# A change to a kernel

A Trainium2 kernel in raw Bass. Each change is traced through the code before it is run; then its result is given, and at the end why.

## The inputs

From the reference program:

~~~python
kernel_name = 'mk_flamingo_gated_d2_seqx_r4_71dd19'
~~~

The reference program's inputs, by name, type and shape:

~~~text
x: float32 [32, 256, 256]
ctx_1024: float32 [32, 256, 256]
g_xattn: float32 [2]
g_ffn: float32 [2]
L0_xattn_wq: float32 [256, 256]
L0_xattn_wk: float32 [256, 256]
L0_xattn_wv: float32 [256, 256]
L0_xattn_wo: float32 [256, 256]
L0_ffn_fast_b: float32 [16, 16]
L0_ffn_w_fc: float32 [1024, 256]
L0_ffn_w_proj: float32 [256, 1024]
L0_ffn_u: float32 [1024, 16]
L0_ffn_v: float32 [16, 256]
L0_ffn_gate: float32 []
L1_ffn_w1: float32 [1024, 256]
L1_ffn_b1: float32 [1024]
L1_ffn_w2: float32 [256, 1024]
L1_ffn_b2: float32 [256]
~~~

## The kernel

This version passes the check below. Parts that the changes do not touch are left out, as marked.

~~~python
from contextlib import ExitStack
import numpy as np
import concourse.bass as bass
from concourse import mybir
F32 = mybir.dt.float32
BF16 = mybir.dt.bfloat16
I32 = mybir.dt.int32
ALU = mybir.AluOpType
ACT = mybir.ActivationFunctionType
AX = mybir.AxisListType
P = 128
NB, S, D = 32, 256, 256
NH, DH = 16, 16
# ... lines 14 to 16 left out
C = D // P
# ... lines 18 to 25 left out
NPAIR = 8
Q_PARTS = [0, 1, 0, 1, 2, 0]
K_PARTS = [0, 0, 1, 1, 0, 2]
MAXROW = DH * len(Q_PARTS)
ROWS = 16
NCH = S // ROWS
class Batch:
# ... lines 33 to 35 left out
    def off(self, k):
        k += self.p
        return Batch(self.half + k // 2, k % 2)
# ... lines 39 to 62 left out
def moments(v, ch, src, w, slot):
    for t in range(T):
        ch.tick(v.bn_stats(w["st"][:, T * slot + t, :], src[:, t, :]))
    ch.hold()
    ch.tick_event()
    for t in range(T):
        ch.tick(v.bn_aggr(w["mv"][:, T * slot + t, :], w["st"][:, T * slot + t, :]))
# ... lines 70 to 80 left out
def attention_phase(nc, io, scr):
    with ExitStack() as ctx:
# ... lines 83 to 100 left out
        qp, kp = sb("qp", [P, 3, C, S], BF16), sb("kp", [P, 3, C, S], BF16)
        qr, kr = sb("qr", [P, C, S]), sb("kr", [P, C, S])
        qst = [sb(f"qst{p}", [P, NH, S], BF16) for p in range(2)]
        kst = [sb(f"kst{p}", [P, NH, S], BF16) for p in range(2)]
# ... lines 105 to 108 left out
        osb, on = sb("osb", [P, NG, S]), sb("on", [P, NG, S])
        rc = sb("rc", [P, NG, S])
        x1 = [sb(f"x1_{p}", [P, T, D]) for p in range(2)]
        xh2, x2T = sb("xh2", [P, T, D]), sb("x2T", [P, C, S])
        rl = sb("rl", [P, 2, 2, S])
        r2 = sb("r2", [P, FT, S])
        x2 = sb("x2", [P, T, D])
        yn, yT, ysq = sb("yn", [P, T, D]), sb("yT", [P, C, S]), sb("ysq", [P, C, S])
        bbs, dt_, dd = sb("bbs", [P, S]), sb("dt_", [P, T, S]), sb("dd", [P, T, S])
        aa = [sb(f"aa{p}", [P, T]) for p in range(2)]
        aaD = [sb(f"aaD{p}", [P, T]) for p in range(2)]
        junk = sb("junk", [P, D])
        wk_ = {"st": sb("ln_st", [P, 3 * T, 6]), "mv": sb("ln_mv", [P, 3 * T, 2]), "v": sb("ln_v", [P, 3 * T]),
               "y": sb("ln_y", [P, 3 * T]), "a": sb("ln_a", [P, 3 * T])}
        setup_weights(nc, io, dict(wqT=wqT, wkT=wkT, wvT=wvT, woT=woT, wfcT=wfcT, wprT=wprT, ident=ident,
                                   ones=ones, sel=sel, gates=gates, vw=vw, qst=qst, kst=kst))
        sc = [ctx.enter_context(nc.psum_tensor(f"sc{r}", [P, 4, S], F32)) for r in range(2)]
        oacc = ctx.enter_context(nc.psum_tensor("oacc", [P, 2, S], F32))
        wb = [ctx.enter_context(nc.psum_tensor(f"wb{r}", [P, 2, S], F32)) for r in range(3)]
        names = ["xhat_t", "ctx_t", "q_mm", "k_mm", "v_mm", "max_t", "sum_bc", "wo_mm", "xh2_t",
                 "fc_mm", "pr_mm", "y_t", "bb_mm", "ab_mm", "s1_mm", "s2_mm", "av_mm",
                 "xT_cp", "cT_cp", "qh_cp", "kh_cp", "vw_cp", "x2T_cp", "relu", "expd", "o_cp", "yT_cp", "bb_cp",
                 "dist", "aa_half", "aa_sum",
                 "ln1", "q_rem", "k_rem", "maxed", "max_split", "recip", "normed", "x1_res", "ln2", "x2_res", "ln3",
                 "d_part",
                 "q_parts_mid", "k_parts_mid", "q_parts", "k_parts", "squared", "y_sq", "maxrow_zero", "cD_cp",
                 "q_out", "k_out", "max_in", "x2_out", "d_out", "vchain", "sp_tick", "pool_tick"]
        e = {n: sem(n) for n in names}
        x_in = [sem(f"x_in{p}") for p in range(2)]
        c_in = [sem(f"c_in{p}") for p in range(2)]
        xr_in = [sem(f"xr_in{p}") for p in range(2)]
# ... lines 140 to 146 stand in the diff
        def run(iteration, eng, chain=None):
            iteration(Batch(-1, 1))
            for n in range(3):
                iteration(Batch(n // 2, n % 2))
            before = chain.n if chain else 0
            iteration(Batch(1, 1))
            start = chain.n if chain else 0
            step = 2 * (start - before)
            with eng.Fori(2, NB // 2 - 1) as h:
                if chain:
                    chain.base = (h - 2) * step
                iteration(Batch(h, 0))
                iteration(Batch(h, 1))
            if chain:
                assert chain.n - start == step
                chain.base = (NB // 2 - 4) * step
            for n in range(NB - 2, NB + 2):
                iteration(Batch(n // 2, n % 2))
        def there(b):
            return not isinstance(b.n, int) or 0 <= b.n < NB
        @block.sync
        def _(sp):
            def w(s, count, most=NB):
                done(sp, s, count, most, e["sp_tick"])
            def load_x_ctx(b):
                w(e["ln1"], b.n - 1)
                sp.dma_start(xin[b.p][:], x_d[b.n].rearrange(tok, p=P)).then_inc(x_in[b.p], 16)
                w(e["ctx_t"], b.n - 1)
                w(e["aa_sum"], b.n - 1)
                sp.dma_start(cin[b.p][:], c_d[b.n].rearrange(tok, p=P)).then_inc(c_in[b.p], 16)
# ... lines 177 to 191 stand in the diff
                                     dram[part].rearrange("(h r) t -> r h t", r=DH)).then_inc(inn[b.p], 16)
            def max_rows(b):
                w(e["max_split"], b.n + 1)
                w(e["s1_mm"], NPAIR * (b.n + 1), NPAIR * NB)
                for part in range(2):
                    sp.dma_start(qst[b.p][MAXROW + part:MAXROW + part + 1, :, :].rearrange("o h (a t) -> o (h a) t", t=P),
                                 nsp[:, part:part + 1, :].rearrange("m o t -> m o t")).then_inc(e["max_in"], 16)
            def store_x2(b):
                w(e["x2_res"], b.n + 1)
                sp.dma_start(scr["x2"][b.n].rearrange(tok, p=P), x2[:]).then_inc(e["x2_out"], 16)
            def store_d(b):
                w(e["dist"], b.n + 1)
                sp.dma_start(scr["d"].rearrange("(t p) b s -> p t b s", p=P)[:, :, b.n, :], dd[:])\
                    .then_inc(e["d_out"], 16)
            load_x_ctx(Batch(0, 0))
            def iteration(i):
                if there(i.off(2)):
# ... lines 209 to 219 stand in the diff
            sp.wait_ge(e["x2_out"], 16 * NB)
            sp.wait_ge(e["d_out"], 16 * NB)
        @block.tensor
        def _(pe):
            def w(s, count, most=NB):
                done(pe, e[s] if isinstance(s, str) else s, count, most)
            def transposes(dst, src):
                for c in range(C):
                    for t in range(T):
                        last = pe.transpose(dst[:, c, t * P:t * P + P], src[:, t, c * P:c * P + P], ident[:])
# ... lines 230 to 241 stand in the diff
                    for c in range(C):
                        last = pe.matmul(wb[bank][:, m, :], wt[:, c, m * P:m * P + P], src[:, c, :],
                                         start=(c == 0), stop=(c == C - 1))
                last.then_inc(e[s], 1)
            def keys(b):
                w("cT_cp", b.n + 1)
                project(b, wkT, cT[b.p], 1, "k_mm")
            def queries(b):
                w("xT_cp", b.n + 1)
                project(b, wqT, xT, 0, "q_mm")
            def values_proj(b):
                w("kh_cp", b.n + 1), w("k_rem", b.n + 1)
                for t in range(T):
                    for c in range(C):
                        last = pe.matmul(wb[1][:, t, :], cT[b.p][:, c, t * P:t * P + P], wvT[:, c, :],
                                         start=(c == 0), stop=(c == C - 1))
                last.then_inc(e["v_mm"], 1)
            def sums(b, half):
                w("o_cp", NG * b.n + 2 * half + 2, NG * NB)
                w("x2_res", b.n - 1)
                w("recip", 2 * b.n + half, 2 * NB)
                for g in range(2):
                    last = pe.matmul(wb[2][:, g, :], sel[:], osb[:, 2 * half + g, :], start=True, stop=True)
# ... lines 265 to 272 stand in the diff
                                         start=(g == 0), stop=(g == NG - 1))
                last.then_inc(e["wo_mm"], 1)
            def scores1(b, c):
                if c < 2:
                    w("expd", NPAIR * b.n + c - 1, NPAIR * NB)
                else:
                    w("maxed", NPAIR * b.n + c - 1, NPAIR * NB)
                if c == 0:
                    w(q_in[b.p], 16 * NQ * (b.half + 1), 16 * NQ * NB)
                    w(k_in[b.p], 16 * NQ * (b.half + 1), 16 * NQ * NB)
                    w("maxrow_zero", b.n - 1)
                for u in range(4):
                    h, t = 2 * c + u // 2, u % 2
                    last = pe.matmul(sc[c % 2][:, u, :], qst[b.p][:, h, t * P:t * P + P], kst[b.p][:, h, :],
                                     start=True, stop=True)
                last.then_inc(e["s1_mm"], 1)
# ... lines 289 to 295 stand in the diff
                    w("maxed", NPAIR * b.n + NPAIR - 1 + c, NPAIR * NB)
                else:
                    w("expd", NPAIR * b.n + c - 1, NPAIR * NB)
                if c == 0:
                    w("max_in", 32 * (b.n + 1), 32 * NB)
                for u in range(4):
                    h, t = 2 * c + u // 2, u % 2
                    last = pe.matmul(sc[c % 2][:, u, :], kst[b.p][:, h, t * P:t * P + P], qst[b.p][:, h, :],
                                     start=True, stop=True)
                last.then_inc(e["s2_mm"], 1)
            def values(b, g):
                w("expd", NPAIR * b.n + 2 * g + 2, NPAIR * NB)
                if g == 0:
                    w("vw_cp", b.n + 1)
                w("o_cp", NG * b.n + g, NG * NB)
                for t in range(T):
                    for j in range(HPG):
                        last = pe.matmul(oacc[HW * j:HW * j + HW, g % 2, :], vw[b.p][:, t, HPG * g + j, :],
                                         pt[(2 * g + j // 2) % 4][:, 2 * (j % 2) + t, :],
                                         start=(t == 0), stop=(t == T - 1))
                last.then_inc(e["av_mm"], 1)
            def xh2_transposes(b):
                w("ln2", b.n + 1)
                w("x1_res", b.n + 1), w("vw_cp", b.n + 3)
                transposes(wb[1], xh2).then_inc(e["xh2_t"], 1)
            def fc(b, k):
# ... lines 322 to 335 stand in the diff
                        last = pe.matmul(wb[bank][:, j, :], wfcT[:, c, f * P:f * P + P], x2T[:, c, :],
                                         start=(c == 0), stop=(c == C - 1))
                last.then_inc(e["fc_mm"], 1)
            def proj(b, t):
                if t == 0:
                    w("relu", 4 * b.n + 3, 4 * NB)
                    w("squared", 4 * (b.n + 1), 4 * NB)
                for f in range(FT):
                    last = pe.matmul(wb[2][:, t, :], r2[:, f, t * P:t * P + P], wprT[:, f, :],
                                     start=(f == 0), stop=(f == FT - 1))
                if t == T - 1:
                    last.then_inc(e["pr_mm"], 1)
            def y_transposes(b):
                w("ln3", b.n + 1)
                w("qh_cp", b.n + 4), w("q_rem", b.n + 4)
                w("max_split", b.n + 3)
                transposes(wb[0], yn).then_inc(e["y_t"], 1)
            def row_norms(b):
                w("y_sq", b.n + 1)
                w("vw_cp", b.n + 4), w("x2T_cp", b.n + 2)
                for c in range(C):
                    last = pe.matmul(wb[1][:, 0, :], ones[:], ysq[:, c, :], start=(c == 0), stop=(c == C - 1))
                last.then_inc(e["bb_mm"], 1)
            def products(b):
                w("yT_cp", b.n + 1), w("cD_cp", b.n + 1)
                for t in range(T):
                    for c in range(C):
                        last = pe.matmul(wb[0][:, t, :], cD[b.p][:, c, t * P:t * P + P], yT[:, c, :],
                                         start=(c == 0), stop=(c == C - 1))
# ... lines 365 to 401 stand in the diff
                    values(i, NG - 1)
                if there(z):
                    xh2_transposes(z)
                if there(y):
                    products(y)
                    row_norms(y)
                if there(i):
                    sums(i, 1)
            run(iteration, pe)
        @block.scalar
        def _(act):
            def w(s, count, most=NB):
                done(act, e[s] if isinstance(s, str) else s, count, most)
            def copy_group(b, g):
                w("av_mm", NG * b.n + g + 1, NG * NB)
                w("normed", 2 * (b.n - 1) + g // 2 + 1, 2 * NB)
                act.activation(osb[:, g, :], oacc[:, g % 2, :], ACT.Copy).then_inc(e["o_cp"], 1)
            def xT_copy(b):
                w("xhat_t", b.n + 1), w("q_mm", b.n)
                act.activation(xT[:], wb[0][:], ACT.Copy).then_inc(e["xT_cp"], 1)
            def cT_copy(b):
                w("ctx_t", b.n + 1), w("cD_cp", b.n - 1), w("v_mm", b.n - 1)
                act.activation(cT[b.p][:], wb[1][:], ACT.Copy).then_inc(e["cT_cp"], 1)
            def kh_copy(b):
                w("k_mm", b.n + 1), w("k_out", 16 * b.n, 16 * NB)
                act.activation(kp[:, 0, :, :], wb[1][:], ACT.Copy).then_inc(e["kh_cp"], 1)
            def qh_copy(b):
                w("q_mm", b.n + 1), w("q_out", 16 * b.n, 16 * NB)
                act.activation(qp[:, 0, :, :], wb[0][:], ACT.Copy, scale=1.0 / 16).then_inc(e["qh_cp"], 1)
            def middle_part(b, rem, r, parts, s):
                w(rem, b.n + 1)
                act.activation(parts[:, 1, :, :], r[:], ACT.Copy).then_inc(e[s], 1)
            def values_copy(b):
                w("v_mm", b.n + 1), w("av_mm", NG * (b.n - 1), NG * NB)
                for t in range(T):
                    last = act.activation(vw[b.p][:, t, :, 0:DH], wb[1][:, t, :].rearrange("p (h m) -> p h m", m=DH),
                                          ACT.Copy)
                last.then_inc(e["vw_cp"], 1)
            def ctx_squares(b):
                w("cD_cp", b.n - 1)
                for t in range(T):
                    if t:
                        act.wait_ge(e["aa_half"], b.n + 1)
                    ins = act.activation(junk[:], cin[b.p][:, t, :], ACT.Square, accum_out=aa[b.p][:, t:t + 1])
                    ins.then_inc(e["aa_half"] if t == 0 else e["aa_sum"], 1)
            def xh2_copy(b):
                w("xh2_t", b.n + 1), w("fc_mm", 4 * b.n, 4 * NB)
                act.activation(x2T[:], wb[1][:], ACT.Copy).then_inc(e["x2T_cp"], 1)
            def relu(b, k):
                w("fc_mm", 4 * b.n + k + 1, 4 * NB)
                w("squared", 4 * b.n + k - 1, 4 * NB)
                act.activation(rl[:, k % 2], wb[FC_BANKS[k]][:], ACT.Relu).then_inc(e["relu"], 1)
            def exps(b, c):
                w("s2_mm", NPAIR * b.n + c + 1, NPAIR * NB)
                w("av_mm", NG * b.n + c // 2 - 1, NG * NB)
                act.activation(pt[c % 4][:], sc[c % 2][:], ACT.Exp).then_inc(e["expd"], 1)
            def yT_copy(b):
                w("y_t", b.n + 1), w("ab_mm", b.n), w("y_sq", b.n)
                act.activation(yT[:], wb[0][:], ACT.Copy).then_inc(e["yT_cp"], 1)
            def bb_copy(b):
                w("bb_mm", b.n + 1), w("d_part", b.n)
                act.activation(bbs[:], wb[1][:, 0, :], ACT.Copy).then_inc(e["bb_cp"], 1)
            def distance(b):
                w("d_part", b.n + 1), w("d_out", 16 * b.n, 16 * NB), w("cD_cp", b.n + 1)
                for t in range(T):
                    last = act.activation(dd[:, t, :], dt_[:, t, :], ACT.Relu, bias=aaD[b.p][:, t:t + 1])
# ... lines 468 to 495 stand in the diff
                    xh2_copy(z)
                if there(i):
                    copy_group(i, NG - 1)
                if there(y):
                    bb_copy(y)
                if there(a):
                    ctx_squares(a)
                if there(y):
                    distance(y)
            run(iteration, act)
        @block.vector
        def _(v):
            ch = Chain(v, e["vchain"])
            def w(s, count, most=NB):
                done(v, e[s] if isinstance(s, str) else s, count, most)
            def apply_norm(dst, src, s, slot):
                for t in range(T):
                    col = T * slot + t
                    last = v.tensor_scalar(dst[:, t, :], src[:, t, :], wk_["mv"][:, col, 0:1],
                                           wk_["y"][:, col:col + 1], ALU.subtract, ALU.mult)
                last.then_inc(e[s], 1)
            def x_moments(b):
                w(x_in[b.p], 16 * (b.half + 1), 16 * NB)
                moments(v, ch, xin[b.p], wk_, 0)
            def ln1(b):
                w("xhat_t", b.n)
                apply_norm(xhat, xin[b.p], "ln1", 0)
            def normalise(b, half):
                w("sum_bc", 2 * b.n + half + 1, 2 * NB), w("normed", 2 * b.n + half - 1, 2 * NB)
                g = slice(2 * half, 2 * half + 2)
                v.reciprocal(rc[:, g, :], wb[2][:]).then_inc(e["recip"], 1)
                w("recip", 2 * b.n + half + 1, 2 * NB), w("wo_mm", b.n)
                v.tensor_tensor(on[:, g, :], osb[:, g, :], rc[:, g, :], ALU.mult).then_inc(e["normed"], 1)
            def residual1(b):
                w("wo_mm", b.n + 1), w(xr_in[b.p], 16 * (b.half + 1), 16 * NB)
                w("x2_res", b.n - 1)
                v.scalar_tensor_tensor(x1[b.p][:], wb[1][:], gates[:, 0:1], xres[b.p][:], ALU.mult, ALU.add)\
                    .then_inc(e["x1_res"], 1)
                w("x1_res", b.n + 1)
# ... lines 535 to 538 left out
            def k_remainder(b):
                w("k_mm", b.n + 1), w("kh_cp", b.n + 1), w("k_parts", b.n)
                v.tensor_tensor(kr[:], wb[1][:], kp[:, 0, :, :], ALU.subtract).then_inc(e["k_rem"], 1)
            def q_remainder(b):
                w("q_mm", b.n + 1), w("qh_cp", b.n + 1), w("q_parts", b.n)
                v.scalar_tensor_tensor(qr[:], wb[0][:], 1.0 / 16, qp[:, 0, :, :], ALU.mult, ALU.subtract)\
                    .then_inc(e["q_rem"], 1)
            def maxima(b, c):
                w("s1_mm", NPAIR * b.n + c + 1, NPAIR * NB)
                if c == 0:
                    w("max_t", b.n)
                v.tensor_reduce(nmax[:, 4 * c:4 * c + 4], sc[c % 2][:], AX.X, ALU.max, negate=True)\
                    .then_inc(e["maxed"], 1)
            def split_max(b):
                w("max_t", b.n + 1), w("max_in", 32 * b.n, 32 * NB)
                ch.link(v.tensor_copy(nsp[:, 0, :], wb[0][0:2 * NH, 0, 0:P]))
                v.tensor_tensor(nsp[:, 1, :], wb[0][0:2 * NH, 0, 0:P], nsp[:, 0, :], ALU.subtract)\
                    .then_inc(e["max_split"], 1)
            def residual2(b):
                w("pr_mm", b.n + 1), w("x2_out", 16 * b.n, 16 * NB)
                v.scalar_tensor_tensor(x2[:], wb[2][:], gates[:, 2:3], x1[b.p][:], ALU.mult, ALU.add)\
                    .then_inc(e["x2_res"], 1)
                w("x2_res", b.n + 1)
                moments(v, ch, x2, wk_, 2)
            def ln3(b):
                w("y_t", b.n)
                apply_norm(yn, x2, "ln3", 2)
            def distance_part(b):
                w("ab_mm", b.n + 1), w("bb_cp", b.n + 1), w("dist", b.n)
                for t in range(T):
                    last = v.scalar_tensor_tensor(dt_[:, t, :], wb[0][:, t, :], -2.0, bbs[:], ALU.mult, ALU.add)
                last.then_inc(e["d_part"], 1)
            x_moments(Batch(0, 0))
            norm_factors(v, ch, wk_, 0, 1)
            ln1(Batch(0, 0))
            w("ln1", 1)
# ... lines 575 to 581 stand in the diff
                if there(z):
                    residual1(z)
                if there(nx):
# ... lines 585 to 598 stand in the diff
                    ln1(nx)
                if there(y):
                    w("ln3", y.n + 1)
                if there(z):
                    w("ln2", z.n + 1)
                if there(nx):
                    w("ln1", nx.n + 1)
                if there(i):
                    normalise(i, 0)
                if there(y):
                    distance_part(y)
                if there(i):
                    normalise(i, 1)
            run(iteration, v, ch)
        @block.gpsimd
# ... lines 614 to 625 stand in the diff
                    pool.tensor_tensor(r2[:, 2 * k:2 * k + 2, :], rl[:, k % 2], rl[:, k % 2], ALU.mult)\
                        .then_inc(e["squared"], 1)
            def y_squares(b):
                w("yT_cp", b.n + 1), w("bb_mm", b.n)
                pool.tensor_tensor(ysq[:], yT[:], yT[:], ALU.mult).then_inc(e["y_sq"], 1)
            def zero_max_rows(b):
                w("s2_mm", NPAIR * (b.n + 1), NPAIR * NB)
                w("cD_cp", b.n + 1)
                pool.memset(qst[b.p][MAXROW:MAXROW + 2, :, :].bitcast(F32), 0.0).then_inc(e["maxrow_zero"], 1)
                w("maxrow_zero", b.n + 1)
            def keep_ctx(b):
                w("aa_sum", b.n + 1), w("dist", b.n - 1)
                pool.tensor_copy(aaD[b.p][:], aa[b.p][:])
                w("cT_cp", b.n + 1), w("ab_mm", b.n - 1)
                pool.tensor_copy(cD[b.p][:], cT[b.p][:]).then_inc(e["cD_cp"], 1)
            def iteration(i):
# ... lines 642 to 652 stand in the diff
def setup_weights(nc, io, o):
    with ExitStack() as ctx:
        def sb(name, shape, dt=F32):
            return ctx.enter_context(nc.sbuf_tensor(name, shape, dt))
        def sem(name):
            return ctx.enter_context(nc.semaphore(name))
        raw = {n: sb("raw_" + n, [P, C, D]) for n in ("wq", "wk", "wv", "wo")}
        wfc, wpr = sb("wfc", [P, FT, D]), sb("wpr", [P, C, F])
        u, vv, fbT = sb("u", [P, FT, RANK]), sb("vv", [RANK, D]), sb("fbT", [RANK, RANK])
        uT, fbv = sb("uT", [RANK, F]), sb("fbv", [RANK, D])
        wop = sb("wop", [P, C, NH, HW])
        scl = sb("scl", [P, FT + C])
        rsc = sb("rsc", [P, FT + C])
        gin = sb("gin", [P, 5])
        ps = [ctx.enter_context(nc.psum_tensor(f"su{r}", [P, 512], F32)) for r in range(4)]
        loaded, consts, quant, turned, copied, tanhd, vch = (sem(n) for n in (
            "w_loaded", "consts", "quantised", "turned", "copied", "tanhd", "w_chain"))
        pch = sem("w_pool_chain")
        block = ctx.enter_context(nc.Block())
        NLOAD = 12
        @block.sync
        def _(sp):
            for n in ("wq", "wk", "wv", "wo"):
                sp.dma_start(raw[n][:], io["L0_xattn_" + n].rearrange("(a p) d -> p a d", p=P)).then_inc(loaded, 16)
            sp.dma_start(wfc[:], io["L0_ffn_w_fc"].rearrange("(a p) d -> p a d", p=P)).then_inc(loaded, 16)
            sp.dma_start(wpr[:], io["L0_ffn_w_proj"].rearrange("(a p) f -> p a f", p=P)).then_inc(loaded, 16)
            sp.dma_start(u[:], io["L0_ffn_u"].rearrange("(a p) r -> p a r", p=P)).then_inc(loaded, 16)
            sp.dma_start(vv[:], io["L0_ffn_v"]).then_inc(loaded, 16)
            sp.dma_start(fbT[:], io["L0_ffn_fast_b"].rearrange("a b -> b a"), allow_slow_non_contiguous=True)\
                .then_inc(loaded, 16)
            sp.dma_start(gin[:, 0:2], io["g_xattn"].partition_broadcast(P)).then_inc(loaded, 16)
# ... lines 684 to 687 left out
        def _(pool):
# ... lines 689 to 693 left out
            for p in range(2):
                pc.link(pool.memset(o["vw"][p][:], 0.0))
                pc.link(pool.memset(o["qst"][p][MAXROW:P, :, :], 0.0))
                pc.link(pool.memset(o["kst"][p][MAXROW:P, :, :], 0.0))
# ... lines 698 to 703 left out
            for p in range(2):
                pc.link(pool.memset(o["kst"][p][MAXROW:MAXROW + 2, :, :], 1.0))
# ... lines 706 to 767 left out
def quantise_rows(v, ch, w, scl, rsc, n, width):
# ... lines 769 to 776 left out
    for a in range(n):
        ch.tick(v.tensor_scalar(w[:, a, :], w[:, a, :], MAGIC, 1.0, ALU.subtract, ALU.min))
# ... lines 779 to 782 left out
def alignment_phase(nc, io, scr):
    with ExitStack() as ctx:
# ... lines 785 to 795 left out
        dram_d = scr["d"].rearrange("i b s -> b i s")
        @block.sync
        def _(sp):
# ... lines 799 to 801 left out
            sp.dma_start(scr["r"][:, 0:1, :], cost[1][:, ROWS - 1:ROWS, :]).then_inc(v_out, 16)
            sp.wait_ge(v_out, 16)
            sp.sem_inc(edge, 1)
            def chunk(h, p, more):
                done(sp, costed, 2 * h + p + 1, NCH, tick)
                sp.dma_start(scr["r"][:, bass.ds((2 * h + p) * ROWS + 1, ROWS), :], cost[p][:]).then_inc(r_out[p], 16)
# ... lines 808 to 852 left out
def path_phase(nc, io, scr, vin, vout):
    with ExitStack() as ctx:
# ... lines 855 to 880 left out
        def _(sp):
            def load(n, h, p):
                sp.dma_start(cur[p][:], scr["r"][n, 1:S + 1, :].rearrange("(t p) s -> p t s", p=P)).then_inc(r_in[p], 16)
                sp.dma_start(prv[p][:], scr["r"][n, 0:S, :].rearrange("(t p) s -> p t s", p=P)).then_inc(r_in[p], 16)
            def store(n, h, p):
                done(sp, stepped, n + 1, NB, tick)
                sp.dma_start(scr["g"].rearrange("(t p) b s -> p t b s", p=P)[:, :, n, :], step[p][:]).then_inc(g_out[p], 16)
# ... lines 888 to 898 left out
            dram_g = scr["g"].rearrange("i b s -> b i s")
# ... lines 900 to 908 left out
        def _(pool):
# ... lines 910 to 917 left out
            def seq(n, h, p, full):
# ... lines 919 to 921 left out
                pool.tensor_tensor(step[p][:], last_[:, :, 1:W], last_[:, :, 0:S], ALU.subtract).then_inc(stepped, 1)
# ... lines 923 to 988 left out
def last_layer_phase(nc, io, scr, vin, vout, out):
    with ExitStack() as ctx:
# ... lines 991 to 1007 left out
        st, mv = sb("st3", [P, T, 6]), sb("mv3", [P, T, 2])
# ... lines 1009 to 1023 left out
        names = ["expand", "xq_t", "h_mm", "hq_t", "o_mm",
                 "xqT_cp", "gelu", "squares", "hqT_cp", "x_round",
# ... lines 1026 to 1032 left out
        def there(b):
            return not isinstance(b.n, int) or 0 <= b.n < NB
# ... lines 1035 to 1055 left out
        def _(sp):
            def w(s, count, most=NB):
                done(sp, s, count, most, e["tick_sp3"])
            def load(b):
                w(e["expand"], b.n - 1)
                w(e["x3_res"], b.n - 1)
                sp.dma_start(x2[b.p][:], scr["x2"][b.n].rearrange(tok, p=P)).then_inc(x_in[b.p], 16)
# ... lines 1063 to 1067 left out
            def iteration(i):
                if there(i.off(3)):
                    load(i.off(3))
                if there(i.off(-1)):
                    store(i.off(-1))
# ... lines 1073 to 1076 left out
        def _(pe):
            def w(s, count, most=NB):
                done(pe, e[s] if isinstance(s, str) else s, count, most)
# ... lines 1080 to 1113 left out
            def iteration(i):
                if there(i.off(2)):
                    expand(i.off(2))
                if there(i.off(1)):
                    hidden(i.off(1))
# ... lines 1119 to 1122 left out
        def _(act):
            def w(s, count, most=NB):
                done(act, e[s] if isinstance(s, str) else s, count, most)
            def activate(b):
# ... lines 1127 to 1129 left out
                for t in range(T):
                    w("gelu", 2 * b.n + t + 1, 2 * NB), w("squares", 2 * b.n + t, 2 * NB)
                    w("x_scaled", b.n + 1)
                    act.activation(sq[:], gl[t][:], ACT.Square, accum_out=ssum[:, t:t + 1]).then_inc(e["squares"], 1)
            def turn_x(b):
                w("x_scaled", b.n + 1), w("xq_t", b.n)
                act.activation(xq[:], xr[:], ACT.Copy, bias=-MAGIC).then_inc(e["x_round"], 1)
                w("xq_t", b.n + 1), w("h_mm", 2 * b.n, 2 * NB)
                act.activation(xqT[:], pt_x[:], ACT.Copy).then_inc(e["xqT_cp"], 1)
# ... lines 1139 to 1142 left out
            def iteration(i):
                if there(i):
                    activate(i)
                if there(i.off(1)):
                    turn_x(i.off(1))
# ... lines 1148 to 1151 left out
        def _(pool):
            def w(s, count, most=NB):
                done(pool, e[s], count, most, e["tick_pool3"])
            def iteration(i):
                a = i.off(1)
# ... lines 1157 to 1167 left out
        def _(v):
            ch = Chain(v, e["chain3"])
            def w(s, count, most=NB):
                done(v, e[s] if isinstance(s, str) else s, count, most)
# ... lines 1172 to 1190 left out
            def centre(b):
                w("x3_res", b.n + 1)
                for t in range(T):
                    ch.tick(v.bn_stats(st[:, t, :], x3[:, t, :]))
                ch.hold()
                ch.tick_event()
                for t in range(T):
                    ch.tick(v.bn_aggr(mv[:, t, :], st[:, t, :]))
                ch.hold()
                for t in range(T):
                    ch.tick(v.tensor_scalar(xc[:, t, :], x3[:, t, :], mv[:, t, 0:1], None, ALU.subtract))
# ... lines 1202 to 1204 left out
            def maxima(b):
                for t in range(T):
                    w("gelu", 2 * b.n + t + 1, 2 * NB)
                    ch.tick(v.tensor_reduce(amax[:, T + t:T + t + 1], gl[t][:], AX.X, ALU.max, apply_absolute_value=True))
                w("squares", 2 * (b.n + 1), 2 * NB)
                ch.tick(v.tensor_scalar(var[:, T:2 * T], ssum[:], 1.0 / F, EPS, ALU.mult, ALU.add))
# ... lines 1211 to 1237 left out
            def iteration(i):
                a, z = i.off(1), i.off(-1)
# ... lines 1240 to 1245 left out
                if there(i):
                    maxima(i)
# ... lines 1248 to 1256 left out
                if there(i.off(3)):
                    path_mask(i.off(3))
            path_mask(Batch(0, 0))
            run(iteration, v, ch)
def setup_last_weights(nc, io, o):
    with ExitStack() as ctx:
# ... lines 1263 to 1303 left out
        def _(v):
# ... lines 1305 to 1312 left out
            for k, (w_, b_) in enumerate(((w1, w1b), (w2, w2b))):
                ch.link(v.tensor_scalar(w_[:], w_[:], rsc[:, k:k + 1], MAGIC, ALU.mult, ALU.add))
                ch.link(v.tensor_scalar(w_[:], w_[:], MAGIC, 1.0, ALU.subtract, ALU.min))
# ... lines 1316 to 1335 left out
def build(nc, io, out):
    scr = {
# ... lines 1338 to 1344 left out
    attention_phase(nc, io, scr)
    with nc.sbuf_tensor("vin", [P, T, NB], F32) as vin, nc.sbuf_tensor("vout", [P, T, NB], F32) as vout:
        alignment_phase(nc, io, scr)
        path_phase(nc, io, scr, vin, vout)
        last_layer_phase(nc, io, scr, vin, vout, out)
# ... lines 1350 to 1369 left out
~~~

## The check

Each version is built for the chip and then run in the instruction-level simulator with its race detector on. The run must end, and the outputs must be finite and agree with the reference within bounds. A version can fail by a data race, a semaphore race, a deadlock, NaN or inf, wrong values, a read of memory that it has not written, or a refusal by the build. The simulator fills memory that was never written with NaN and refuses most reads of bytes that still belong to an earlier tile. The race detector takes semaphore waits and drains, with what follows from them, as order. Queue order serves between TensorE's matmuls and transposes, except in the row-tile case below; on another engine it does not order a compute instruction's write after an earlier compute instruction's read, whatever the distance. It also counts as data races, when nothing orders them, two engines on one PSUM bank and 32-partition quadrant, reads included; two matmuls from different row tiles of one tiling mode into one bank and quadrant; and two Pool instructions in which different Q7 cores both read or both write the same 16 partitions, the cores being counted from each operand's start partition. A wait on an engine's compute instruction covers its earlier compute instructions. Most reads of SBUF or PSUM bytes last written under another tensor's name are refused, padding included.

## Change 1, to the kernel above

~~~diff
--- before.py
+++ after.py
@@ -140,7 +140,7 @@
         q_in = [sem(f"q_in{p}") for p in range(2)]
         k_in = [sem(f"k_in{p}") for p in range(2)]
         NQ = len(Q_PARTS)
-        FC_BANKS = (0, 1, 2, 0)
+        FC_BANKS = (2, 0, 2, 0)
         tok = "(t p) d -> p t d"
         x_d, c_d = io["x"], io["ctx_1024"]
         block = ctx.enter_context(nc.Block())
@@ -177,15 +177,16 @@
             def load_res(b):
                 w(e["x1_res"], b.n - 1)
                 sp.dma_start(xres[b.p][:], x_d[b.n].rearrange(tok, p=P)).then_inc(xr_in[b.p], 16)
+            STACKS = ((kp, "k_parts", "k_out", scr["k"], kst, k_in, K_PARTS),
+                      (qp, "q_parts", "q_out", scr["q"], qst, q_in, Q_PARTS))
             def restack(b):
-                for parts, made, out, dram, st, inn, order in (
-                        (kp, "k_parts", "k_out", scr["k"], kst, k_in, K_PARTS),
-                        (qp, "q_parts", "q_out", scr["q"], qst, q_in, Q_PARTS)):
+                for parts, made, out, dram, st, inn, order in STACKS:
                     w(e[made], b.n + 1)
                     w(inn[1 - b.p], 16 * NQ * (b.off(-1).half + 1), 16 * NQ * NB)
                     sp.dma_start(dram.rearrange("a (m p) t -> p (a m) t", p=P),
                                  parts[:].rearrange("p a m t -> p (a m) t")).then_inc(e[out], 16)
-                    w(e["s2_mm"], NPAIR * (b.n - 1), NPAIR * NB)
+                w(e["s2_mm"], NPAIR * (b.n - 1), NPAIR * NB)
+                for parts, made, out, dram, st, inn, order in STACKS:
                     w(e[out], 16 * (b.n + 1), 16 * NB)
                     for blk, part in enumerate(order):
                         sp.dma_start(st[b.p][DH * blk:DH * blk + DH, :, :],
@@ -209,11 +210,12 @@
                     load_x_ctx(i.off(2))
                 if there(i):
                     load_res(i)
+                if there(i.off(1)):
+                    restack(i.off(1))
+                if there(i):
                     max_rows(i)
                 if there(i.off(-2)):
                     store_x2(i.off(-2))
-                if there(i.off(1)):
-                    restack(i.off(1))
                 if there(i.off(-2)):
                     store_d(i.off(-2))
             run(iteration, sp)
@@ -230,12 +232,11 @@
                 return last
             def turn_x(b):
                 w("ln1", b.n + 1)
-                w("max_split", b.n)
-                w("qh_cp", b.n), w("q_rem", b.n)
+                w("d_part", b.n - 3)
                 transposes(wb[0], xhat).then_inc(e["xhat_t"], 1)
             def turn_ctx(b):
                 w(c_in[b.p], 16 * (b.half + 1), 16 * NB)
-                w("vw_cp", b.n), w("x1_res", b.n - 1)
+                w("bb_cp", b.n - 3)
                 transposes(wb[1], cin[b.p]).then_inc(e["ctx_t"], 1)
             def project(b, wt, src, bank, s):
                 for m in range(C):
@@ -265,8 +266,7 @@
                 last.then_inc(e["sum_bc"], 1)
             def out_proj(b):
                 w("normed", 2 * (b.n + 1), 2 * NB)
-                w("relu", 4 * (b.n - 1) + 2, 4 * NB)
-                w("vw_cp", b.n + 2)
+                w("vw_cp", b.n + 3)
                 for t in range(T):
                     for g in range(NG):
                         last = pe.matmul(wb[1][:, t, :], on[:, g, t * P:t * P + P], woT[:, g, :],
@@ -289,7 +289,7 @@
             def max_transpose(b):
                 w("maxed", NPAIR * (b.n + 1), NPAIR * NB)
                 w("relu", 4 * (b.n - 1), 4 * NB)
-                w("qh_cp", b.n + 1), w("q_rem", b.n + 1)
+                w("qh_cp", b.n + 2), w("q_rem", b.n + 2)
                 pe.transpose(wb[0][0:2 * NH, 0, 0:P], nmax[:], ident[:]).then_inc(e["max_t"], 1)
             def scores2(b, c):
                 if c < 2:
@@ -322,14 +322,11 @@
                 bank = FC_BANKS[k]
                 if k == 0:
                     w("x2T_cp", b.n + 1)
-                    w("d_part", b.n), w("max_split", b.n + 2)
-                    w("qh_cp", b.n + 3), w("q_rem", b.n + 3)
+                    w("recip", 2 * (b.n + 2), 2 * NB)
                 elif k == 1:
-                    w("bb_cp", b.n)
-                elif k == 2:
-                    w("recip", 2 * (b.n + 2), 2 * NB)
-                elif k == 3:
-                    w("relu", 4 * b.n + 1, 4 * NB)
+                    w("qh_cp", b.n + 4), w("q_rem", b.n + 4), w("max_split", b.n + 2)
+                else:
+                    w("relu", 4 * b.n + k - 1, 4 * NB)
                 for j in range(2):
                     f = 2 * k + j
                     for c in range(C):
@@ -365,37 +362,52 @@
                 last.then_inc(e["ab_mm"], 1)
             def iteration(i):
                 a, z, y = i.off(1), i.off(-1), i.off(-2)
-                for k in range(4):
-                    if there(y):
-                        fc(y, k)
-                    if there(i):
-                        scores1(i, 2 * k)
-                        scores1(i, 2 * k + 1)
+                if there(a):
+                    turn_ctx(a)
+                if there(i):
+                    scores1(i, 0)
+                    scores1(i, 1)
+                if there(a):
+                    turn_x(a)
+                    keys(a)
+                if there(i):
+                    scores1(i, 2)
+                if there(y):
+                    fc(y, 0)
+                if there(i):
+                    scores1(i, 3)
+                if there(a):
+                    queries(a)
+                if there(i):
+                    scores1(i, 4)
+                if there(a):
+                    values_proj(a)
+                if there(i):
+                    scores1(i, 5)
+                if there(y):
+                    fc(y, 1)
+                if there(i):
+                    scores1(i, 6)
+                if there(y):
+                    fc(y, 2)
+                if there(i):
+                    scores1(i, 7)
+                if there(y):
+                    fc(y, 3)
                 if there(z):
                     out_proj(z)
                 if there(i):
                     max_transpose(i)
                 if there(y):
                     proj(y, 0)
-                if there(a):
-                    turn_x(a)
-                    turn_ctx(a)
-                if there(y):
                     proj(y, 1)
                 for c in range(NPAIR):
                     if there(i):
                         scores2(i, c)
                         if c % 2 == 1 and c >= 3:
                             values(i, (c - 3) // 2)
-                    if there(a):
-                        if c == 0:
-                            keys(a)
-                        if c == 2:
-                            queries(a)
-                        if c == 4:
-                            values_proj(a)
-                    if there(i) and c == 6:
-                        sums(i, 0)
+                        if c == 6:
+                            sums(i, 0)
                 if there(y):
                     y_transposes(y)
                 if there(i):
@@ -468,28 +480,25 @@
                 last.then_inc(e["dist"], 1)
             def iteration(i):
                 a, z, y = i.off(1), i.off(-1), i.off(-2)
-                if there(y):
-                    for k in range(4):
+                if there(a):
+                    cT_copy(a)
+                    xT_copy(a)
+                    kh_copy(a)
+                if there(y):
+                    relu(y, 0)
+                if there(a):
+                    middle_part(a, "k_rem", kr, kp, "k_parts_mid")
+                    qh_copy(a)
+                    values_copy(a)
+                    middle_part(a, "q_rem", qr, qp, "q_parts_mid")
+                if there(y):
+                    for k in range(1, 4):
                         relu(y, k)
-                if there(a):
-                    xT_copy(a)
-                    cT_copy(a)
                 for c in range(NPAIR):
                     if there(i):
                         exps(i, c)
                         if c % 2 == 1 and c >= 3:
                             copy_group(i, (c - 3) // 2)
-                    if there(a):
-                        if c == 1:
-                            kh_copy(a)
-                        if c == 2:
-                            middle_part(a, "k_rem", kr, kp, "k_parts_mid")
-                        if c == 3:
-                            qh_copy(a)
-                        if c == 4:
-                            middle_part(a, "q_rem", qr, qp, "q_parts_mid")
-                        if c == 5:
-                            values_copy(a)
                 if there(y):
                     yT_copy(y)
                 if there(z):
@@ -575,7 +584,16 @@
             def iteration(i):
                 a, nx, z, y = i.off(1), i.off(2), i.off(-1), i.off(-2)
                 if there(i):
-                    for c in range(NPAIR):
+                    for c in range(3):
+                        maxima(i, c)
+                if there(a):
+                    k_remainder(a)
+                if there(i):
+                    maxima(i, 3)
+                if there(a):
+                    q_remainder(a)
+                if there(i):
+                    for c in range(4, NPAIR):
                         maxima(i, c)
                     split_max(i)
                 slots = [k for k, b in enumerate((nx, z, y)) if there(b)]
@@ -585,14 +603,10 @@
                     x_moments(nx)
                 if there(y):
                     residual2(y)
-                if there(a):
-                    k_remainder(a)
                 if slots:
                     norm_factors(v, ch, wk_, slots[0], slots[-1] + 1)
                 if there(y):
                     ln3(y)
-                if there(a):
-                    q_remainder(a)
                 if there(z):
                     ln2(z)
                 if there(nx):
@@ -614,12 +628,11 @@
         def _(pool):
             def w(s, count, most=NB):
                 done(pool, e[s], count, most, e["pool_tick"])
-            def parts(b):
-                for made, r, pt_ in (("k_parts", kr, kp), ("q_parts", qr, qp)):
-                    w(made + "_mid", b.n + 1)
-                    pool.tensor_tensor(pt_[:, 2, :, :], r[:], pt_[:, 1, :, :], ALU.subtract).then_inc(e[made], 1)
-            def squares(b):
-                for k in range(4):
+            def parts(b, made, r, pt_):
+                w(made + "_mid", b.n + 1)
+                pool.tensor_tensor(pt_[:, 2, :, :], r[:], pt_[:, 1, :, :], ALU.subtract).then_inc(e[made], 1)
+            def squares(b, ks):
+                for k in ks:
                     w("relu", 4 * b.n + k + 1, 4 * NB)
                     if k == 0:
                         w("pr_mm", b.n)
@@ -642,11 +655,15 @@
                 a, z, y = i.off(1), i.off(-1), i.off(-2)
                 if there(z):
                     keep_ctx(z)
+                if there(y):
+                    squares(y, (0,))
+                if there(a):
+                    parts(a, "k_parts", kr, kp)
+                    parts(a, "q_parts", qr, qp)
+                if there(y):
+                    squares(y, (1, 2, 3))
+                if there(z):
                     zero_max_rows(z)
-                if there(y):
-                    squares(y)
-                if there(a):
-                    parts(a)
                 if there(y):
                     y_squares(y)
             run(iteration, pool)
~~~

### Trace

1. Hunks in order.
 - FC_BANKS (0,1,2,0) becomes (2,0,2,0): feed-forward outputs use wb[2] and wb[0] only.
 - SP `restack`: both stores to DRAM first, then `s2_mm`, then both groups of loads. In the iteration, `restack(i+1)` moves ahead of `max_rows(i)` and `store_x2`.
 - PE waits change: `turn_x` keeps `ln1` and takes `d_part` b-3; `turn_ctx` takes `bb_cp` b-3; `out_proj` takes `vw_cp` b+3; `max_transpose` takes `qh_cp`/`q_rem` b+2; `fc` is rewritten for its banks.
 - PE order: the projections of a=i+1 move between the scores1 of i.
 - ACT: copies of a move to the front, interleaved with relu(y).
 - DVE: `k_remainder` goes after maxima 2, `q_remainder` after maxima 3.
 - Pool: `parts` is split; squares(y,0) precedes it, and zero_max_rows(z) moves to after squares.

2. Bank order for wb[0] on PE in iteration i (a=i+1, z=i-1, y=i-2): turn_x(a), queries(a), fc(y,1), fc(y,3), max_transpose(i), y_transposes(y), products(y). For wb[1]: turn_ctx(a), keys(a), values_proj(a), out_proj(z), xh2_transposes(z), row_norms(y). For wb[2]: fc(y,0), fc(y,2), proj(y), sums(i,0), sums(i,1). Each [P,2,S] fp32 tile is 2 KiB, one bank.

3. wb[0] handovers. turn_x(a) follows products(y of i-1 = i-3); its reader is distance_part, `d_part`. turn_x has b=i+1 and calls `w("d_part", b.n - 3)`, count i-2, which means batches 0..i-3 are done. Exact. queries(a) waits for `xT_cp` a+1, the reader of turn_x. fc(y,1) with b=i-2 waits `qh_cp` b+4 = i+2, so batch i+1 is done, `q_rem` likewise; `max_split` b+2 = i covers batch i-1. fc(y,3) takes `relu` 4b+2, relu(0) and relu(1) done; relu 1 read wb[0]. max_transpose(i) waits `relu` 4(i-1), relus of i-2 all done, and qh_cp i+2. y_transposes(y) waits `max_split` b+3 = i+1 and qh_cp b+4. products waits `yT_cp`. wb[0] is closed at interior batches.

4. wb[0] edges. Does the cap in `done` matter? Its body is left out; with `most=NB` it appears to cap counts at the total, and non-positive counts to need no wait. At i=NB, NB+1, fc(y) waits qh_cp min(i+2,NB): complete. At i=-1 only a=0 is present: turn_x(0) waits ln1 1, produced by the DVE prologue. i=0: turn_x(1) follows queries(0) and max_transpose(-1), which is absent. queries(0) was read by qh_copy(0) and q_remainder(0); is turn_x(1) ordered after those? In i=0 scores1(0,0) precedes it on PE and waits q_in for batch 0, loaded after q_parts(0), after q_parts_mid(0), after q_rem(0) and qh_cp(0). The order is transitive. In i=1, turn_x(2) with d_part 0: last wb[0] user is max_transpose(0), reader split_max(0); scores2(0,0) waits `max_in` 32, the DMA that waits `max_split`, so PE passed it already. Also closed.

5. wb[1]. turn_ctx(a) follows row_norms(i-3), reader bb_copy; the wait `bb_cp` b-3 = i-2 covers batch i-3. At i=0, turn_ctx(1) precedes scores1(0,0), and `bb_cp` -2 does nothing. Prior users: turn_ctx(0), keys(0), values_proj(0), in iteration -1. Readers: cT_copy(0), kh_copy(0), k_remainder(0), values_copy(0). keys(0) itself waits cT_cp, values_proj(0) kh_cp and k_rem. Is values_copy(0) ordered before turn_ctx(1)'s write to wb[1]? The removed wait `vw_cp` b.n = 1 gave precisely that.

6. Does something else carry vw_cp 1 to PE before turn_ctx(1)? In iteration -1 PE runs turn_ctx(0), turn_x(0), keys(0), queries(0), values_proj(0); z=-2 and y=-3 are absent, so out_proj, xh2_transposes and row_norms are skipped. Iteration 0 opens with `turn_ctx(a)`, a=1: waits c_in[1] 16 and bb_cp -2. c_in[1] for batch 1: load_x_ctx(1) is issued in SP iteration -1 (i.off(2)=1) with `ctx_t` 0 and `aa_sum` 0: no dependence on vw_cp. So turn_ctx(1) starts right behind values_proj(0), while values_copy(0) on ACT waits for v_mm 1 and reads `wb[1][:, t, :]`. PE then writes the same bank as ACT reads, with nothing between.

7. turn_ctx(1) follows values_proj(0) in PE's FIFO; values_copy waits on v_mm of that very matmul, and no wait left in turn_ctx(1) puts it before turn_ctx(1). The only other possibility is a hidden wait in `done` or `transposes`; line 230's neighbour shows `transposes` as plain pe.transpose calls, and `done` receives count -2. With batch 1, a count of -2 would not hold anything either. Is the transpose a whole-bank write? dst wb[1][:, c, ...], C=2, T=2: all 512 columns, 128 partitions, so the bank and quadrants coincide with the values_copy read.

8. The next trip for comparison: turn_ctx(2) at i=1 has bb_cp -1. Before it on PE in i=0 come values_proj(1), then values(0,0), which waits vw_cp 1 only. values_copy(1) precedes exps(0,0) in ACT order, and scores2/values wait `expd`, an ACT completion later than values_copy(1); a wait on an engine's compute instruction covers its earlier compute instructions. So i=1 is closed through expd. The hole is at i=0 only, where iteration -1 contains no exps. In the steady state, out_proj's `vw_cp` b+3 = i+2 covers values_copy(i+1), also right.

9. wb[2]: fc(y,0) waits `recip` 2(b+2)=2i, normalise(i-1) done, and sums(i-1,1) was the last writer. fc(y,2) waits relu 4b+1. proj waits `relu` 4b+3 and squared 4(b+1). sums(i,0) waits `x2_res` b-1 = i-1, residual2(i-2) done. Closed.

10. Deadlock check. PE scores1(i,3) needs maxed 2 (c-1=2), so maxima 0 and 1; k_remainder(a) sits after maxima 2 and needs keys(a), issued earlier, and kh_cp. scores1(i,4) needs maxima 0..2; values_proj needs k_rem, after maxima 2, whose scores1(i,2) is issued. scores1(i,5) needs maxima 3, after k_remainder. q_remainder needs queries, issued before scores1 4. ACT middle_part(k) waits k_rem, qh_copy waits q_mm, values_copy waits v_mm, middle_part(q) waits q_rem: all in feasible order. relu(y,0) precedes them with fc(y,0) before scores1 3. Pool's squares(0) then parts matches. kh_copy waits k_out of b, from the earlier restack. No cycle seen.

11. SP: restack(a) before max_rows(i) needs s2_mm 8(a-1)=8i, so scores2(i-1): done. Its q_parts come from Pool before zero_max_rows(z). zero_max_rows(z) feeds scores1(i+1,0) by `maxrow_zero` b-1 = i; correct.

12. Weighing: the SP, DVE and Pool moves close. The one open handover is turn_ctx(1) against values_copy(0), a PE write and ACT read of wb[1] with no edge, on every schedule as the race detector counts order. It arises in the first iterations, before any output. The forecast is a data race on a PSUM bank.

Verdict before the run: it fails with a data race (chance of passing: 8 in 100).

### Result

The version failed with a data race.

~~~text
PsumBankConflict: PSUM bank conflict (core 0): Activation READ(wb1) and the earlier PE WRITE(wb1) both use PSUM bank 6, partitions 0-31, and nothing orders them: the earlier instruction is PE instruction #101 and engine Activation is only synchronized with PE instructions through #97.
Prior Instruction I-907 :  PE Matmult out=[dt.float32@wb1_set+384:[[512, 128], [1, 128]]] in=[dt.float32@ident_set:[[128, 128], [1, 128]], dt.float32@cin1_set+384:[[512, 128], [1, 128]]] start_tensor_calc=True stop_tensor_calc=True is_transpose=True tile_size=(128, 128) tile_position=(0, 0)  update:S[ctx_t]++1
Current Instruction I-2977 : ACT Activation wait:S[v_mm]>=1 out=[dt.float32@vw0_set:[[1024, 128], [32, 16], [1, 16]]] in=[dt.float32@wb1_set:[[512, 128], [1, 256]], 0, 1, 0] func=ActivationFunctionType.Copy 
~~~

## Trying a fix

Steps 5 and 6 found this: the prior PE #101 is turn_ctx(1)'s fourth transpose, from cin1; Activation, synchronized through #97, is values_copy(0) reading wb1. Restore `vw_cp`. Two other dropped orders are mended: fc's last `d_part`, and Pool work before `zero_max_rows`.

~~~diff
--- before.py
+++ after.py
@@ -237,5 +237,5 @@
             def turn_ctx(b):
                 w(c_in[b.p], 16 * (b.half + 1), 16 * NB)
-                w("bb_cp", b.n - 3)
+                w("vw_cp", b.n), w("bb_cp", b.n - 3)
                 transposes(wb[1], cin[b.p]).then_inc(e["ctx_t"], 1)
             def project(b, wt, src, bank, s):
@@ -326,4 +326,5 @@
                 elif k == 1:
                     w("qh_cp", b.n + 4), w("q_rem", b.n + 4), w("max_split", b.n + 2)
+                    w("d_part", b.n)
                 else:
                     w("relu", 4 * b.n + k - 1, 4 * NB)
@@ -644,4 +645,5 @@
             def zero_max_rows(b):
                 w("s2_mm", NPAIR * (b.n + 1), NPAIR * NB)
+                w("q_parts", b.n + 3), w("squared", 4 * b.n, 4 * NB)
                 w("cD_cp", b.n + 1)
                 pool.memset(qst[b.p][MAXROW:MAXROW + 2, :, :].bitcast(F32), 0.0).then_inc(e["maxrow_zero"], 1)
~~~

`vw_cp` 1 holds turn_ctx(1) behind values_copy(0). At i=NB+1, `d_part` NB-1 orders fc(NB-1,1) after distance_part(NB-2), which capped counts leave open. The Pool waits order the memset from partition 96 after parts and squares on other cores. Every producer stands earlier in program order, so no cycle is expected; the left-out `done` and another hidden hazard remain the risk. Chance of passing: 85 in 100.

The patched version passed the check.

The run bears out `vw_cp`, the only one of the added waits that orders the reported pair: this cures the fault. The patched version was not run on a chip. Apart from the restored `vw_cp` in `turn_ctx`, the `d_part` in `fc`, and starting the Pool memset only after `parts` and `squares` complete, the change stands. The forecast's "capped counts" rests on the left-out `done`.

## Why change 1 failed

The check's rule decides: two engines on one PSUM bank and quadrant need an order, reads included. Before the change `w("vw_cp", b.n)` in `turn_ctx` gave it. In iteration 0 the order through `q_in` comes too late, because `turn_ctx(1)` stands before `scores1(0, 0)`.

On Pool, queue order does not keep one Q7 core behind another. The memset starts at partition 96, so core 0 writes there, while core 6 writes those partitions in `parts` and `squares`. Before the change the memset's wait on `cD_cp` covered the Pool instruction before it; after the move it no longer does.

A chip is exposed too (not run): the Trainium skill's PSUM page says that a TensorE write at the same time as a ScalarE read on one bank and quadrant raises `PSUM_COLLISION` and spoils reads. A transpose that lands first replaces the values.

The trace in hindsight. Steps 5 to 7 decided it, and the message confirms their pair.

Step 4, "fc(y) waits qh_cp min(i+2,NB): complete", does not close `wb[0]` at i = 33. `fc(31, 1)` overwrites `products(30)`; `recip` stops at 64, which precedes `distance_part(30)` on DVE, and `x2T_cp` 32 rests on `ln2(31)`, also earlier. Nothing printed orders that read. The same step's "turn_x(2) with d_part 0" miscounts without effect: `b.n - 3` is -1 there.

Steps 11 and 12 also pass the Pool move, though nothing printed orders `zero_max_rows` after all of the `parts` and `squares` now in front of it: in iteration 1 `parts` is open, later the last two `squares`. So "one open handover" is false: there are three. The patched version closes the others with `d_part` at count 31, and with `q_parts` and `squared`; no run showed a failure at either.

Step 9, "sums(i-1,1) was the last writer", fails at i = 33: it is `proj(30, 1)`, covered through `x2T_cp`.

The caps in step 4 rest on the left-out `done`.

To carry over. When a block moves within a software-pipelined iteration and its waits are thinned, check each bank's previous reader in the first and last iterations, where the neighbours that carried the order are absent; on Pool, where different cores serve the same partitions in two instructions, check also that a wait still orders them.
